# A change to a kernel

A Trainium2 kernel in raw Bass. Each change is traced through the code before it is run; then its result is given, and at the end why.

## The inputs

From the reference program:

~~~python
kernel_name = 'mk_gnn_resnorm_d1_gnn_r8_9a40d8'
~~~

The reference program's inputs, by name, type and shape:

~~~text
x: float32 [6250, 128]
src: int32 [100000]
dst: int32 [100000]
edge_type_6: int32 [100000]
node_type_3: int32 [6250]
L0_gnn_Wk: float32 [5, 3, 128, 128]
L0_gnn_Wq: float32 [5, 3, 128, 128]
L0_gnn_Wv: float32 [5, 3, 128, 128]
L0_gnn_Wa: float32 [5, 3, 128, 128]
L0_gnn_rel_pri: float32 [5, 4, 6]
L0_gnn_rel_att: float32 [5, 4, 6, 32, 32]
L0_gnn_rel_msg: float32 [5, 4, 6, 32, 32]
L0_gnn_skip: float32 [5, 3]
~~~

## The kernel

This version passes the check below. Parts that the changes do not touch are left out, as marked.

~~~python
from contextlib import ExitStack
import concourse.bass as bass
from concourse import mybir
F32 = mybir.dt.float32
BF16 = mybir.dt.bfloat16
I32 = mybir.dt.int32
ALU = mybir.AluOpType
ACT = mybir.ActivationFunctionType
AX = mybir.AxisListType.X
P = 128
N, E, D, H, HD = 6250, 100000, 128, 4, 32
NT, ET, L = 3, 6, 5
TILES = -(-N // P)
LAST = N - (TILES - 1) * P
CHUNKS = -(-E // P)
CB = -(-CHUNKS // P)
STEPS = CHUNKS + TILES - 1
QUADS = -(-STEPS // 4)
SP_ = 4 * QUADS
BS, BQ = 32, 8
BLOCKS = QUADS // BQ
assert BLOCKS * BQ == QUADS and BS * H == P and BS == 4 * BQ
RING = 2 * BQ
LAG = BQ + 4
ITERS = (QUADS - 2 * RING) // RING
assert QUADS == 2 * RING + ITERS * RING
TU = 8
TN = 13
TNS = -(-TILES // TN)
assert TN >= 8
TITERS = (TILES - 1 - 2 * TU) // TU
assert TILES == 2 * TU + TITERS * TU + 1
ROW = 2 * D
AW = D + H
BIG = 1.5e38
NO_DST = 30000.0
EPS = 1e-5
R4 = D // 32
def gnn(nc, x, src, dst, etype, ntype, Wk, Wq, Wv, Wa, pri, att, msg, skip, out):
    table = nc.dram_tensor("table", (TILES * P * ET, ROW), F32, kind="Internal").ap()
    table_tiles = table.rearrange("(t p e) c -> t p (e c)", p=P, e=ET)
    with ExitStack() as ctx:
        def sb(name, shape, dt=F32):
            return ctx.enter_context(nc.sbuf_tensor(name, shape, dt))
        def sem(name):
            return ctx.enter_context(nc.semaphore(name))
        ps = ctx.enter_context(nc.psum_tensor("ps", [P, 8, 512], F32))
        psf = ps[:].rearrange("p b c -> p (b c)")
        ident = sb("ident", [P, P])
# ... lines 50 to 69 left out
        tmask = sb("tmask", [P, TILES, NT])
        alpha = sb("alpha", [P, L, TILES])
# ... lines 72 to 74 left out
        wq = sb("wq", [P, NT, D])
        wv = sb("wv", [P, NT, D])
        wa = sb("wa", [P, NT, D])
        attw = sb("attw", [P, ET, D])
        msgw = sb("msgw", [P, ET, D])
        priw = sb("priw", [P, H, ET])
        h = sb("h", [P, TILES, D])
        qn = sb("qn", [P, TILES, D])
        acc_ = sb("acc", [P, TILES + 1, AW])
        acc = acc_[:, 0:TILES, :]
# ... lines 85 to 105 left out
        off = [0]
        def carve(*shape):
            n = 1
            for v in shape:
                n *= v
            v = flat[:, off[0]:off[0] + n]
            off[0] += n
            assert off[0] <= RING * 4 * ROW
            return v
        tab = carve(2, ET * ROW).rearrange("p (b e c) -> p b e c", b=2, e=ET)
        hm = carve(2, NT * D).rearrange("p (b t c) -> p b t c", b=2, t=NT)
        hmT = carve(2, NT * D).rearrange("p (b t c) -> p b t c", b=2, t=NT)
        kvT = carve(2, 2 * D).rearrange("p (b t c) -> p b t c", b=2, t=2)
        rden = carve(TILES, H).rearrange("p (t c) -> p t c", c=H)
        s_load = sem("graph_loaded")
        s_x = sem("x_loaded")
        s_pool0 = sem("constants_ready")
        s_pre = sem("prepare_dve")
        s_prepe = sem("prepare_pe")
        s_w = sem("weights_loaded")
        s_wa = sem("wa_loaded")
        s_phase = sem("phase_ends")
        s_held = sem("waits_held")
        s_hm = sem("masked_ready")
        s_tr = sem("transposed")
        s_hmT = sem("masked_transposed")
        s_kvq = sem("kvq_done")
        s_kvT = sem("kv_copied")
        s_qn = sem("q_copied")
        s_tabp = sem("table_products")
        s_tabk = sem("table_k_half")
        s_tabv = sem("table_v_half")
        s_tabst = [sem(f"table_stored{i}") for i in range(2)]
        s_hn = sem("normalised")
        s_g = sem("wa_product")
        s_h = sem("h_updated")
        s_gath = [sem(f"gathered{i}") for i in range(RING)]
# ... lines 143 to 157 left out
        def positions(eng, body):
            for k in range(RING):
                body(k, k, 0, k // BQ)
            with eng.Fori(0, ITERS) as it:
                for k in range(RING):
                    body(it * RING + (RING + k), k, it + 1, it * 2 + (2 + k // BQ))
            for q in range(QUADS - RING, QUADS + LAG + 1):
                body(q, q % RING, q // RING, q // BQ)
        def tiles(eng, body):
            for k in range(TU):
                body(k, k % 2, k // 2)
            with eng.Fori(0, TITERS) as it:
                for k in range(TU):
                    body(it * TU + (TU + k), k % 2, it * (TU // 2) + (TU + k) // 2)
            for k in range(TILES - TU - 1, TILES):
                body(k, k % 2, k // 2)
        def stores_before(l, b, pair):
            return (l * (TILES - TILES // 2 if b == 0 else TILES // 2) + pair) * 16
        def at(i, n=1):
            return bass.ds(i, n)
        def tiles_of(q, engine):
            _, ts = nc.values_load_multi_w_load_instructions(
                tile_of[0:1, at(4 * q, 4)], engines=[engine], min_val=0, max_val=TILES - 1,
                skip_runtime_bounds_check_because="a step's tile counts the tiles 1..TILES-1 that began before it")
            return ts
        def is_first(v, n=1):
            return isinstance(v, int) and v < n
        def beyond(v, total=QUADS):
            return isinstance(v, int) and v >= total
        def summed(q):
            a = q - LAG
            return None if is_first(a, 0) or beyond(a) else a
        def piece(slot, n):
            k = slot % BQ
            return (None, None) if k > 3 or is_first(n) or beyond(n - 1, BLOCKS) else (k, n - 1)
        def is_last(v, total):
            return isinstance(v, int) and v == total - 1
        def hold(eng, semaphore, value):
            eng.wait_ge(semaphore, value)
            eng.sem_inc(s_held, 1)
        def end_phase(eng, number):
            eng.drain().then_inc(s_phase, 1)
            hold(eng, s_phase, 5 * number)
        PER = 3
        def number(l, k):
            return 2 + l * PER + k
        def layers(eng, edges_, output_, project_, last=None):
            end_phase(eng, 1)
            project_(0, 0)
            end_phase(eng, 2)
            def one(l):
                edges_(l)
                end_phase(eng, number(l, 1))
                output_(l)
                end_phase(eng, number(l, 2))
            with eng.Fori(0, L - 1) as l:
                one(l)
                project_(l + 1, 1)
                end_phase(eng, number(l, 3))
            one(L - 1)
            if last:
                last()
        def tr_base(l, out_):
            return l * (2 * TILES) + (TILES if out_ else 0)
        SM = 4
# ... lines 223 to 229 left out
        def prep_arrays():
            return ((dst_f.rearrange("p (k c) -> p k c", k=CB), 0),
                    (idx_f.rearrange("p (k c) -> p k c", k=CB), 1))
        def prep_sel(kb):
            return flat[:, 1024 + kb * SP_:1024 + (kb + 1) * SP_]
        def prep_dst():
            return step_dst
        block = ctx.enter_context(nc.Block())
        @block.sync
        def _(sp):
# ... lines 240 to 261 left out
            sp.dma_start(h[:, 0:TILES - 1, :], x[0:(TILES - 1) * P, :].rearrange("(t p) c -> p t c", p=P)
                         ).then_inc(s_x, 16)
            sp.dma_start(h[0:LAST, TILES - 1, :], x[(TILES - 1) * P:N, :]).then_inc(s_x, 16)
            sp.wait_ge(s_x, 32)
            def weights(l):
                for w, d in ((wk, Wk), (wq, Wq), (wv, Wv)):
                    for r in range(R4):
                        sp.dma_start(w[32 * r:32 * r + 32, :, :],
                                     d[at(l), :, r:D:R4, :].rearrange("l t i o -> (l i) t o")).then_inc(s_w, 16)
                for w, d in ((attw, att), (msgw, msg)):
                    for hh in range(H):
                        a, b = HD * hh, HD * hh + HD
                        sp.dma_start(w[a:b, :, a:b],
                                     d[at(l), hh, :, :, :].rearrange("l t i o -> (l i) t o")).then_inc(s_w, 16)
                sp.dma_start(priw[:], pri[at(l), :, :].broadcast_to((P, H, ET))).then_inc(s_w, 16)
            WN = 16 * (3 * R4 + 2 * H + 1)
            def wa_load(l):
                for r in range(R4):
                    sp.dma_start(wa[32 * r:32 * r + 32, :, :],
                                 Wa[at(l), :, r:D:R4, :].rearrange("l t i o -> (l i) t o")).then_inc(s_wa, 16)
            def edges_(l):
                wa_load(l)
                hold(sp, s_wa, l * (16 * R4) + 16 * R4)
                if not isinstance(l, int):
                    weights(l + 1)
                    hold(sp, s_w, l * WN + 2 * WN)
            def project_(l, later):
                def body(t, b, pair):
                    hold(sp, s_tabk, l * TILES + t + 1)
                    hold(sp, s_tabv, l * TILES + t + 1)
                    sp.dma_start(table_tiles[at(t), :, :].rearrange("t p c -> (t p) c"),
                                 tab[:, b].rearrange("p e c -> p (e c)")).then_inc(s_tabst[b], 16)
                tiles(sp, body)
                for b in range(2):
                    n = TILES - TILES // 2 if b == 0 else TILES // 2
                    hold(sp, s_tabst[b], l * (n * 16) + n * 16)
# ... lines 298 to 300 left out
            def last():
                xin = flat[:, 0:TILES * D].rearrange("p (t c) -> p t c", t=TILES)
                sp.dma_start(xin[:, 0:TILES - 1, :],
                             x[0:(TILES - 1) * P, :].rearrange("(t p) c -> p t c", p=P)).then_inc(s_x, 16)
                sp.dma_start(xin[0:LAST, TILES - 1, :], x[(TILES - 1) * P:N, :]).then_inc(s_x, 16)
                sp.wait_ge(s_h, L * TILES + 1)
                sp.dma_start(out[0:(TILES - 1) * P, :].rearrange("(t p) c -> p t c", p=P),
                             h[:, 0:TILES - 1, :]).then_inc(s_out, 16)
                sp.dma_start(out[(TILES - 1) * P:N, :], h[0:LAST, TILES - 1, :]).then_inc(s_out, 16)
                sp.wait_ge(s_out, 32)
            layers(sp, edges_, lambda l: None, project_, last)
        @block.gpsimd
        def _(pool):
            pool.memset(raw_dst[:, (CB - 1) * P:CB * P].bitcast(I32),
                        int(NO_DST)).then_inc(s_pool0, 1)
            pool.memset(raw_src[:, (CB - 1) * P:CB * P].bitcast(I32), 0)
            pool.memset(flat[:, (CB - 1) * P:CB * P].bitcast(I32), 0)
            pool.memset(attw[:], 0.0)
            pool.memset(msgw[:], 0.0)
            pool.memset(h[:, TILES - 1, :], 0.0)
            pool.memset(oh[:].rearrange("p a b c -> p (a b c)").bitcast(I32)[:, TILES - 1:TILES], 0)
            pool.drain().then_inc(s_pool0, 2)
# ... lines 323 to 330 left out
            pool.iota(iota_s, [[1, SP_]], base=0,
                      channel_multiplier=0, allow_small_or_imprecise_dtypes=True)
            pool.drain().then_inc(s_pool0, 1)
            def masked(source, t, b):
                pool.tensor_tensor(
                    hm[:, b].rearrange("p t (r i) -> p t r i", r=R4),
                    source.rearrange("p (t i r) -> p t r i", t=1, r=R4).broadcast_to((P, NT, R4, 32)),
                    tmask[:, at(t), :].rearrange("p a (t r i) -> p (a t) r i", r=1, i=1
                                                 ).broadcast_to((P, NT, R4, 32)), ALU.mult)
            def edges_(l):
                def body(q, slot, use, n):
                    if beyond(q):
                        return
                    if not is_first(q, RING):
                        hold(pool, s_wm, l * QUADS + q - (RING - 1))
                    half = slot // BQ
                    if is_first(q):
                        pool.tensor_copy(idx_now[:], idx[:, 0:2 * BS].rearrange("p (a c) -> p a c", a=2))
                        pool.drain()
                    if slot % BQ == 0 and not is_first(q, RING):
                        hold(pool, s_idx, l * (BLOCKS - 2) + n - 1)
                    for j in range(4):
                        c = 4 * (slot % BQ) + j
                        pool.indirect_dma_start(
                            out=rows[:, slot, j, :], out_offset=None, in_=table,
                            in_offset=bass.IndirectOffsetOnAxis(ap=idx_now[:, half, c:c + 1], axis=0)
                        ).then_inc(s_gath[slot], 16)
                positions(pool, body)
            def output_(l):
                def body(t, b, pair):
                    if is_first(t):
                        hold(pool, s_hn, l * TNS + 1)
                    elif not is_first(t, TU) and b == 0:
                        hold(pool, s_hn, l * TNS + TNS)
                    if not is_first(t, 2):
                        hold(pool, s_tr, tr_base(l, 1) + t - 1)
                    masked(acc[:, at(t), 0:D].rearrange("p a c -> p (a c)"), t, b)
                    pool.drain().then_inc(s_hm, 1)
                tiles(pool, body)
            def project_(l, later):
                def body(t, b, pair):
                    if not is_first(t, 2):
                        hold(pool, s_tr, tr_base(l, 0) + t - 1)
                    masked(h[:, at(t), :].rearrange("p a b -> p (a b)"), t, b)
                    pool.drain().then_inc(s_hm, 1)
                tiles(pool, body)
            layers(pool, edges_, output_, project_)
        @block.tensor
        def _(pe):
# ... lines 380 to 409 left out
                if a == 0:
                    pe.matmul(ps[:, 7, 0:BLOCKS], prod[:, 1, P:2 * P], dloc[:, 0:BLOCKS * BS:BS], start=True, stop=True)
                pe.drain().then_inc(s_prepe, 1)
            def turn(l, out_):
                def go(t, b):
                    pe.wait_ge(s_hm, tr_base(l, out_) + t + 1)
                    if not is_first(t, 2):
                        pe.wait_ge(s_hmT, tr_base(l, out_) + t - 1)
                    for t3 in range(NT):
                        last = pe.transpose(ps[:, b, t3 * P:(t3 + 1) * P], hm[:, b, t3, :], ident[:])
                    last.then_inc(s_tr, 1)
                return go
            def project_(l, later):
                go = turn(l, 0)
                def products(t, b):
                    if not is_first(t):
                        pe.wait_ge(s_kvT, l * TILES + t)
                    if not is_first(t, 2):
                        pe.wait_ge(s_tabk, l * TILES + t - 1)
                        pe.wait_ge(s_tabv, l * TILES + t - 1)
                    o = 1 - b
                    for a, w in enumerate((attw, msgw)):
                        for k in range(2):
                            last = pe.matmul(ps[:, 4 + 2 * a + k, 0:3 * D], kvT[:, o, a, :],
                                             w[:, 3 * k:3 * k + 3, :].rearrange("p e c -> p (e c)"),
                                             start=True, stop=True)
                    last.then_inc(s_tabp, 1)
                def body(t, b, pair):
                    if is_first(t):
                        go(0, 0)
                    if not is_last(t, TILES):
                        go(t + 1, 1 - b)
                    pe.wait_ge(s_hmT, tr_base(l, 0) + t + 1)
                    if not is_first(t, 2):
                        pe.wait_ge(s_kvT, l * TILES + t - 1)
                        pe.wait_ge(s_qn, l * TILES + t - 1)
                    for a, w in enumerate((wk, wv)):
                        for t3 in range(NT):
                            pe.matmul(ps[:, 2 + b, a * P:(a + 1) * P], w[:, t3, :], hmT[:, b, t3, :],
                                      start=(t3 == 0), stop=(t3 == NT - 1))
                    for t3 in range(NT):
                        last = pe.matmul(ps[:, 2 + b, 2 * P:3 * P], hmT[:, b, t3, :], wq[:, t3, :],
                                         start=(t3 == 0), stop=(t3 == NT - 1))
                    last.then_inc(s_kvq, 1)
                    if not is_first(t):
                        products(t, b)
                    if is_last(t, TILES):
                        products(t + 1, 1 - b)
                tiles(pe, body)
            def output_(l):
                go = turn(l, 1)
                def body(t, b, pair):
                    if is_first(t):
                        go(0, 0)
                    if not is_last(t, TILES):
                        go(t + 1, 1 - b)
                    pe.wait_ge(s_hmT, tr_base(l, 1) + t + 1)
                    if not is_first(t, 2):
                        pe.wait_ge(s_h, l * TILES + t - 1)
                    for t3 in range(NT):
                        last = pe.matmul(ps[:, 2 + b, 0:D], hmT[:, b, t3, :], wa[:, t3, :],
                                         start=(t3 == 0), stop=(t3 == NT - 1))
                    last.then_inc(s_g, 1)
                tiles(pe, body)
            def edges_(l):
                def turn_onehot(q, b, pair):
                    pe.wait_ge(s_oh[b], l * (QUADS // 2) + pair + 1)
                    if not is_first(q):
                        pe.wait_ge(s_ohT, l * QUADS + q)
                    pb = ps[:, 0, :].bitcast(BF16)
                    for j in range(4):
                        last = pe.transpose(pb[:, j * P:(j + 1) * P], oh[:, b, j, :], identb[:])
                    last.then_inc(s_ohp, 1)
# ... lines 483 to 502 left out
                def body(q, slot, use, n):
                    b = slot % 2
                    if is_first(q):
                        turn_onehot(0, 0, 0)
                    if not beyond(q + 1):
                        turn_onehot(q + 1, 1 - b, use * (RING // 2) + (slot + 1) // 2)
                    if not beyond(q):
                        ts = tiles_of(q, mybir.EngineType.PE)
                        pe.wait_ge(s_ohT, l * QUADS + q + 1)
                        if not is_first(q, 2):
                            pe.wait_ge(s_dot, l * QUADS + q - 1)
                        for j in range(4):
                            last = pe.matmul(ps[:, 2 + b, j * P:(j + 1) * P], ohT[:, b, j, :],
                                             qn[:, at(ts[j]), :].rearrange("p a c -> p (a c)"),
                                             start=True, stop=True)
                        last.then_inc(s_qe, 1)
                    a = summed(q)
                    if a is not None:
                        ta = tiles_of(a, mybir.EngineType.PE)
                        pe.wait_ge(s_ohf, l * QUADS + a + 1)
                        pe.wait_ge(s_wm, l * QUADS + a + 1)
                        if not is_first(a, 2):
                            pe.wait_ge(s_add, l * QUADS + a - 1)
                        for i in range(2):
                            bank = ps[:, 4 + 2 * b + i, :]
                            pe.matmul(bank[:, AW:2 * AW], identb[:], zeros[:], start=True, stop=True)
                            pe.matmul(bank[:, 0:AW], ohf[:, b, 2 * i, :], wmsg[:, b, 2 * i, :],
                                      start=False, stop=True, skip_group_check=True)
                            on = nc.s_assert_within(
                                ta[2 * i + 1] - ta[2 * i], 0, 1,
                                skip_runtime_bounds_check_because="a step moves on by one tile at most")
                            last = pe.matmul(bank[:, at(on * AW, AW)],
                                             ohf[:, b, 2 * i + 1, :], wmsg[:, b, 2 * i + 1, :],
                                             start=False, stop=True, skip_group_check=True)
                        last.then_inc(s_agg, 1)
                    k, m = piece(slot, n)
                    if k is not None:
                        softmax_piece(k, m, 1 - slot // BQ)
                positions(pe, body)
            layers(pe, edges_, output_, project_)
        @block.scalar
        def _(act):
            def copied(l, out_):
                def body(t, b, pair):
                    act.wait_ge(s_tr, tr_base(l, out_) + t + 1)
                    if not is_first(t, 2):
                        act.wait_ge(s_g if out_ else s_kvq, l * TILES + t - 1)
                    act.copy(hmT[:, b].rearrange("p a c -> p (a c)"), ps[:, b, 0:NT * P]).then_inc(s_hmT, 1)
                return body
            def project_(l, later):
                turned = copied(l, 0)
                def v_half(t, b, pair):
                    act.wait_ge(s_tabp, l * TILES + t + 1)
                    if not is_first(t, 2):
                        act.wait_ge(s_tabst[b], stores_before(l, b, pair))
                    act.copy(tab[:, b, :, D:ROW].rearrange("p (k e) c -> p k e c", k=2),
                             ps[:, 6:8, 0:3 * D].rearrange("p k (e c) -> p k e c", e=3)).then_inc(s_tabv, 1)
                def body(t, b, pair):
                    if is_first(t):
                        turned(0, 0, 0)
                    if not is_last(t, TILES):
                        turned(t + 1, 1 - b, None)
                    act.wait_ge(s_kvq, l * TILES + t + 1)
                    if not is_first(t, 2):
                        act.wait_ge(s_tabp, l * TILES + t - 1)
                    act.copy(kvT[:, b].rearrange("p a c -> p (a c)"), ps[:, 2 + b, 0:2 * P]).then_inc(s_kvT, 1)
                    if not is_first(t):
                        v_half(t - 1, 1 - b, pair - 1 + b)
                    if is_last(t, TILES):
                        v_half(t, b, pair)
                tiles(act, body)
            def edges_(l):
                squares = prod[:, 1, :].bitcast(BF16).rearrange("p (u c) -> p u c", u=2)
                def onehot(out_, q, b, turn, used=None):
                    if isinstance(q, int):
                        act.drain()
                    for j in range(4):
                        act.activation(squares[:, turn % 2, j * P:(j + 1) * P], iota_n[:], ACT.Square,
                                       bias=dloc[:, at(4 * q + j)], scale=-1.0)
                    act.drain()
                    if used is not None:
                        act.wait_ge(s_agg, used)
                    return act.activation(out_[:, b].rearrange("p s c -> p (s c)"), squares[:, turn % 2, :],
                                          ACT.Relu, bias=ones[:, 0:1], scale=-1.0)
                def body(q, slot, use, n):
                    b = slot % 2
                    turn = 3 * (slot // 2)
                    if is_first(q):
                        onehot(oh, 0, 0, 1).then_inc(s_oh[0], 1)
                    if not beyond(q):
                        act.wait_ge(s_ohp, l * QUADS + q + 1)
                        if not is_first(q, 2):
                            act.wait_ge(s_qe, l * QUADS + q - 1)
                        act.copy(ohT[:, b].rearrange("p s c -> p (s c)"),
                                 ps[:, 0, :].bitcast(BF16)[:, 0:4 * P]).then_inc(s_ohT, 1)
                    k, m = piece(slot, n)
                    if k == 3:
                        act.wait_ge(s_smd, l * (SM * BLOCKS) + SM * m + 3)
                        act.activation(fade4[:, 1, :], fade4[:, 0, :], ACT.Exp)
                        act.activation(aT[:], aT[:], ACT.Exp).then_inc(s_sme, 1)
                    if b == 0 and not beyond(q + 2):
                        onehot(oh, q + 2, b, turn).then_inc(s_oh[b], 1)
                    a = summed(q + 1)
                    if a is not None:
                        onehot(ohf, a, 1 - b, turn + 1 + b, None if is_first(a, 2) else l * QUADS + a - 1).then_inc(s_ohf, 1)
                positions(act, body)
            act.wait_ge(s_load, 16 * 12)
            act.activation(beta[:, :, 0:NT], alpha[:, :, 0:NT], ACT.Exp, scale=-1.0).then_inc(s_act, 1)
            def last():
                act.wait_ge(s_smd, L * SM * BLOCKS + 1)
                act.activation(prod[:, 0, 0:TILES], prod[:, 1, 0:TILES], ACT.Sqrt).then_inc(s_act, 1)
            layers(act, edges_, lambda l: tiles(act, copied(l, 1)), project_, last)
        @block.vector
        def _(dve):
            f2 = "p a b c -> p (a b c)"
# ... lines 618 to 652 left out
            def two(v):
                return v.rearrange("p (k c) -> p k c", k=2)
# ... lines 655 to 667 left out
            def repeated(v):
                return v[:, 0:4 * QUADS].rearrange("p (s h) -> p s h", h=1).broadcast_to((P, 4 * QUADS, H))
# ... lines 670 to 676 left out
            def to_cap(o, v):
                return dve.tensor_scalar(o, v, 2 * BIG, -BIG, ALU.mult, ALU.add)
# ... lines 679 to 694 left out
            def by_block(v):
                return v[:, 0:4 * QUADS].rearrange("p (n s) -> p n s", s=BS)
            dve.tensor_tensor(join_fwd[:, :, 1:BS + 1], by_block(one), by_block(join), ALU.min)
            dve.tensor_tensor(join_bwd[:], one, join[:, 1:SP_ + 1], ALU.min)
            NB = BLOCKS * P
# ... lines 700 to 741 left out
            dve.tensor_scalar(beta[:], alpha[:], -1.0, 1.0, ALU.mult, ALU.add)
            def project_(l, later):
                dve.tensor_scalar(priw[:], priw[:], float(HD) ** -0.5, None, ALU.mult)
                dve.drain()
                def k_half(t, b, pair):
                    dve.wait_ge(s_tabp, l * TILES + t + 1)
                    if not is_first(t, 2):
                        dve.wait_ge(s_tabst[b], stores_before(l, b, pair))
                    for k in range(2):
                        last = dve.tensor_tensor(
                            tab[:, b, 3 * k:3 * k + 3, 0:D].rearrange("p e (h c) -> p e h c", h=H),
                            ps[:, 4 + k, 0:3 * D].rearrange("p (e h c) -> p e h c", e=3, h=H),
                            priw[:, :, 3 * k:3 * k + 3].rearrange("p h (e c) -> p e h c", c=1
                                                                 ).broadcast_to((P, 3, H, HD)), ALU.mult)
                    last.then_inc(s_tabk, 1)
                def body(t, b, pair):
                    dve.wait_ge(s_kvq, l * TILES + t + 1)
                    dve.wait_ge(s_kvT, l * TILES + t + 1)
                    dve.tensor_copy(qn[:, at(t), :].rearrange("p a c -> p (a c)"),
                                    ps[:, 2 + b, 2 * P:3 * P]).then_inc(s_qn, 1)
                    if not is_first(t):
                        k_half(t - 1, 1 - b, pair - 1 + b)
                    if is_last(t, TILES):
                        k_half(t, b, pair)
                tiles(dve, body)
            def output_(l):
                dve.tensor_scalar(rden, acc[:, :, D:AW], 0.5, None, ALU.max)
                dve.drain()
                dve.reciprocal(rden, rden)
                dve.drain()
                for a in range(0, TILES, TN):
                    z = min(a + TN, TILES)
                    rows_ = acc[:, a:z, 0:D].rearrange("p t (h c) -> p t h c", h=H)
                    dve.tensor_tensor(rows_, rows_,
                                      rden[:, a:z, :].rearrange("p t (h c) -> p t h c", c=1
                                                                ).broadcast_to((P, z - a, H, HD)),
                                      ALU.mult).then_inc(s_hn, 1)
                dve.tensor_tensor(h[:], h[:], beta[:, at(l), :].rearrange("p a (t c) -> p (a t) c", c=1
                                                                          ).broadcast_to((P, TILES, D)), ALU.mult)
                dve.drain()
                def body(t, b, pair):
                    hrow = h[:, at(t), :].rearrange("p a c -> p (a c)")
                    dve.wait_ge(s_g, l * TILES + t + 1)
                    dve.scalar_tensor_tensor(out=hrow, in0=ps[:, 2 + b, 0:D],
                                             scalar=alpha[:, at(l), at(t)].rearrange("p a b -> p (a b)"),
                                             in1=hrow, op0=ALU.mult, op1=ALU.add).then_inc(s_h, 1)
                tiles(dve, body)
            def edges_(l):
                def onehot(q, b):
                    for j in range(4):
                        last = dve.tensor_scalar(oh[:, b, j, :], iota_nb[:], dloc[:, at(4 * q + j)], None,
                                                 ALU.is_equal)
                    return last
                def softmax_piece(k, n, par):
                    g = l * (SM * BLOCKS) + SM * n
                    def maxima():
                        dve.tensor_tensor_scan(mT[:], seg_now[:, 0:P], mT[:], -BIG, ALU.min, ALU.max)
                        dve.drain()
                        dve.tensor_tensor_scan(mT[:, ::-1], seg_now[:, 1:P + 1][:, ::-1], mT[:, ::-1], -BIG,
                                               ALU.min, ALU.max)
                        dve.drain()
# ... lines 803 to 875 left out
                    def add_window(i):
                        if c is not None:
                            window = acc_[:, at(ts[2 * i], 2), :].rearrange("p a c -> p (a c)")
                            dve.tensor_tensor(window, window, ps[:, 4 + 2 * (1 - b) + i, 0:2 * AW], ALU.add)
# ... lines 880 to 911 left out
            def last():
                xin = flat[:, 0:TILES * D].rearrange("p (t c) -> p t c", t=TILES)
                stat = prod[:, 1, 0:TILES]
                bc = stat.rearrange("p (t c) -> p t c", c=1).broadcast_to((P, TILES, D))
                dve.wait_ge(s_x, 64)
                dve.tensor_tensor(h[:, 0:TILES - 1, :], h[:, 0:TILES - 1, :], xin[:, 0:TILES - 1, :], ALU.add)
                dve.tensor_tensor(h[0:LAST, TILES - 1, :], h[0:LAST, TILES - 1, :], xin[0:LAST, TILES - 1, :], ALU.add)
                dve.drain()
                dve.tensor_reduce(stat, h[:], AX, ALU.add)
                dve.drain()
                dve.tensor_scalar(stat, stat, 1.0 / D, None, ALU.mult)
                dve.drain()
                dve.tensor_tensor(h[:], h[:], bc, ALU.subtract)
                dve.drain()
                dve.tensor_tensor(acc[:, :, 0:D], h[:], h[:], ALU.mult)
                dve.drain()
                dve.tensor_reduce(stat, acc[:, :, 0:D], AX, ALU.add)
                dve.drain()
                dve.tensor_scalar(stat, stat, 1.0 / D, EPS, ALU.mult, ALU.add)
                dve.drain().then_inc(s_smd, 1)
                dve.wait_ge(s_act, 2)
                dve.reciprocal(stat, prod[:, 0, 0:TILES])
                dve.drain()
                dve.tensor_tensor(h[:], h[:], bc, ALU.mult)
                dve.drain().then_inc(s_h, 1)
            layers(dve, edges_, output_, project_, last)
_INS = ['x', 'src', 'dst', 'edge_type_6', 'node_type_3', 'L0_gnn_Wk', 'L0_gnn_Wq', 'L0_gnn_Wv', 'L0_gnn_Wa',
        'L0_gnn_rel_pri', 'L0_gnn_rel_att', 'L0_gnn_rel_msg', 'L0_gnn_skip']
def kernel(**inputs):
# ... lines 941 to 946 left out
    for name in _INS:
        a = _np.ascontiguousarray(inputs[name])
        arrays[f"in_{name}"] = a
        args.append(nc.dram_tensor(f"in_{name}", a.shape, _mybir.dt.from_np(a.dtype), kind="ExternalInput").ap())
    args.append(nc.dram_tensor("out_0", (N, D), _mybir.dt.float32, kind="ExternalOutput").ap())
# ... lines 952 to 955 left out
~~~

## The check

Each version is built for the chip and then run in the instruction-level simulator with its race detector on. The run must end, and the outputs must be finite and agree with the reference within bounds. A version can fail by a data race, a semaphore race, a deadlock, NaN or inf, wrong values, a read of memory that it has not written, or a refusal by the build. The simulator fills memory that was never written with NaN and refuses most reads of bytes that still belong to an earlier tile.

## Change 1, to the kernel above

~~~diff
--- before.py
+++ after.py
@@ -25,9 +25,6 @@
 ITERS = (QUADS - 2 * RING) // RING
 assert QUADS == 2 * RING + ITERS * RING
 TU = 8
-TN = 13
-TNS = -(-TILES // TN)
-assert TN >= 8
 TITERS = (TILES - 1 - 2 * TU) // TU
 assert TILES == 2 * TU + TITERS * TU + 1
 ROW = 2 * D
@@ -75,8 +72,8 @@
         wq = sb("wq", [P, NT, D])
         wv = sb("wv", [P, NT, D])
         wa = sb("wa", [P, NT, D])
-        attw = sb("attw", [P, ET, D])
-        msgw = sb("msgw", [P, ET, D])
+        attw = sb("attw", [P, ET, HD])
+        msgw = sb("msgw", [P, ET, HD])
         priw = sb("priw", [P, H, ET])
         h = sb("h", [P, TILES, D])
         qn = sb("qn", [P, TILES, D])
@@ -113,10 +110,13 @@
             assert off[0] <= RING * 4 * ROW
             return v
         tab = carve(2, ET * ROW).rearrange("p (b e c) -> p b e c", b=2, e=ET)
-        hm = carve(2, NT * D).rearrange("p (b t c) -> p b t c", b=2, t=NT)
         hmT = carve(2, NT * D).rearrange("p (b t c) -> p b t c", b=2, t=NT)
         kvT = carve(2, 2 * D).rearrange("p (b t c) -> p b t c", b=2, t=2)
+        staged = carve(2, D).rearrange("p (b c) -> p b c", b=2)
+        aggT = carve(2, D).rearrange("p (b c) -> p b c", b=2)
         rden = carve(TILES, H).rearrange("p (t c) -> p t c", c=H)
+        share = carve(TILES, NT).rearrange("p (t c) -> p t c", c=NT)
+        type_row = carve(TILES, P)
         s_load = sem("graph_loaded")
         s_x = sem("x_loaded")
         s_pool0 = sem("constants_ready")
@@ -126,7 +126,8 @@
         s_wa = sem("wa_loaded")
         s_phase = sem("phase_ends")
         s_held = sem("waits_held")
-        s_hm = sem("masked_ready")
+        s_types = sem("types_loaded")
+        s_hm = sem("staged_ready")
         s_tr = sem("transposed")
         s_hmT = sem("masked_transposed")
         s_kvq = sem("kvq_done")
@@ -136,7 +137,7 @@
         s_tabk = sem("table_k_half")
         s_tabv = sem("table_v_half")
         s_tabst = [sem(f"table_stored{i}") for i in range(2)]
-        s_hn = sem("normalised")
+        s_hn = sem("denominators_ready")
         s_g = sem("wa_product")
         s_h = sem("h_updated")
         s_gath = [sem(f"gathered{i}") for i in range(RING)]
@@ -265,27 +266,36 @@
             sp.wait_ge(s_x, 32)
             def weights(l):
                 for w, d in ((wk, Wk), (wq, Wq), (wv, Wv)):
-                    for r in range(R4):
-                        sp.dma_start(w[32 * r:32 * r + 32, :, :],
-                                     d[at(l), :, r:D:R4, :].rearrange("l t i o -> (l i) t o")).then_inc(s_w, 16)
-                for w, d in ((attw, att), (msgw, msg)):
-                    for hh in range(H):
-                        a, b = HD * hh, HD * hh + HD
-                        sp.dma_start(w[a:b, :, a:b],
+                    sp.dma_start(w[:], d[at(l), :, :, :].rearrange("l t i o -> (l i) t o")).then_inc(s_w, 16)
+                for hh in range(H):
+                    a, b = HD * hh, HD * hh + HD
+                    for w, d in ((attw, att), (msgw, msg)):
+                        sp.dma_start(w[a:b, :, :],
                                      d[at(l), hh, :, :, :].rearrange("l t i o -> (l i) t o")).then_inc(s_w, 16)
                 sp.dma_start(priw[:], pri[at(l), :, :].broadcast_to((P, H, ET))).then_inc(s_w, 16)
-            WN = 16 * (3 * R4 + 2 * H + 1)
+            WN = 16 * (3 + 2 * H + 1)
             def wa_load(l):
-                for r in range(R4):
-                    sp.dma_start(wa[32 * r:32 * r + 32, :, :],
-                                 Wa[at(l), :, r:D:R4, :].rearrange("l t i o -> (l i) t o")).then_inc(s_wa, 16)
+                sp.dma_start(wa[:], Wa[at(l), :, :, :].rearrange("l t i o -> (l i) t o")).then_inc(s_wa, 16)
+            def types_load():
+                whole = (TILES - 1) * P
+                sp.dma_start(type_row[:, 0:whole].bitcast(I32),
+                             ntype[0:whole].rearrange("(o n) -> o n", o=1).broadcast_to((P, whole))
+                             ).then_inc(s_types, 16)
+                sp.dma_start(type_row[:, whole:N].bitcast(I32),
+                             ntype[whole:N].rearrange("(o n) -> o n", o=1).broadcast_to((P, LAST))
+                             ).then_inc(s_types, 16)
             def edges_(l):
                 wa_load(l)
-                hold(sp, s_wa, l * (16 * R4) + 16 * R4)
+                hold(sp, s_wa, l * 16 + 16)
                 if not isinstance(l, int):
                     weights(l + 1)
                     hold(sp, s_w, l * WN + 2 * WN)
+            def output_(l):
+                if not isinstance(l, int):
+                    types_load()
             def project_(l, later):
+                if not later:
+                    types_load()
                 def body(t, b, pair):
                     hold(sp, s_tabk, l * TILES + t + 1)
                     hold(sp, s_tabv, l * TILES + t + 1)
@@ -308,15 +318,13 @@
                              h[:, 0:TILES - 1, :]).then_inc(s_out, 16)
                 sp.dma_start(out[(TILES - 1) * P:N, :], h[0:LAST, TILES - 1, :]).then_inc(s_out, 16)
                 sp.wait_ge(s_out, 32)
-            layers(sp, edges_, lambda l: None, project_, last)
+            layers(sp, edges_, output_, project_, last)
         @block.gpsimd
         def _(pool):
             pool.memset(raw_dst[:, (CB - 1) * P:CB * P].bitcast(I32),
                         int(NO_DST)).then_inc(s_pool0, 1)
             pool.memset(raw_src[:, (CB - 1) * P:CB * P].bitcast(I32), 0)
             pool.memset(flat[:, (CB - 1) * P:CB * P].bitcast(I32), 0)
-            pool.memset(attw[:], 0.0)
-            pool.memset(msgw[:], 0.0)
             pool.memset(h[:, TILES - 1, :], 0.0)
             pool.memset(oh[:].rearrange("p a b c -> p (a b c)").bitcast(I32)[:, TILES - 1:TILES], 0)
             pool.drain().then_inc(s_pool0, 2)
@@ -331,12 +339,6 @@
             pool.iota(iota_s, [[1, SP_]], base=0,
                       channel_multiplier=0, allow_small_or_imprecise_dtypes=True)
             pool.drain().then_inc(s_pool0, 1)
-            def masked(source, t, b):
-                pool.tensor_tensor(
-                    hm[:, b].rearrange("p t (r i) -> p t r i", r=R4),
-                    source.rearrange("p (t i r) -> p t r i", t=1, r=R4).broadcast_to((P, NT, R4, 32)),
-                    tmask[:, at(t), :].rearrange("p a (t r i) -> p (a t) r i", r=1, i=1
-                                                 ).broadcast_to((P, NT, R4, 32)), ALU.mult)
             def edges_(l):
                 def body(q, slot, use, n):
                     if beyond(q):
@@ -357,21 +359,21 @@
                         ).then_inc(s_gath[slot], 16)
                 positions(pool, body)
             def output_(l):
+                hold(pool, s_hn, l + 1)
                 def body(t, b, pair):
-                    if is_first(t):
-                        hold(pool, s_hn, l * TNS + 1)
-                    elif not is_first(t, TU) and b == 0:
-                        hold(pool, s_hn, l * TNS + TNS)
                     if not is_first(t, 2):
                         hold(pool, s_tr, tr_base(l, 1) + t - 1)
-                    masked(acc[:, at(t), 0:D].rearrange("p a c -> p (a c)"), t, b)
+                    pool.tensor_tensor(staged[:, b, :].rearrange("p (h c) -> p h c", h=H),
+                                       acc[:, at(t), 0:D].rearrange("p a (h c) -> p (a h) c", h=H),
+                                       rden[:, at(t), :].rearrange("p a (h c) -> p (a h) c", c=1
+                                                                   ).broadcast_to((P, H, HD)), ALU.mult)
                     pool.drain().then_inc(s_hm, 1)
                 tiles(pool, body)
             def project_(l, later):
                 def body(t, b, pair):
                     if not is_first(t, 2):
                         hold(pool, s_tr, tr_base(l, 0) + t - 1)
-                    masked(h[:, at(t), :].rearrange("p a b -> p (a b)"), t, b)
+                    pool.tensor_copy(staged[:, b, :], h[:, at(t), :].rearrange("p a c -> p (a c)"))
                     pool.drain().then_inc(s_hm, 1)
                 tiles(pool, body)
             layers(pool, edges_, output_, project_)
@@ -410,29 +412,25 @@
                 if a == 0:
                     pe.matmul(ps[:, 7, 0:BLOCKS], prod[:, 1, P:2 * P], dloc[:, 0:BLOCKS * BS:BS], start=True, stop=True)
                 pe.drain().then_inc(s_prepe, 1)
-            def turn(l, out_):
+            def project_(l, later):
                 def go(t, b):
-                    pe.wait_ge(s_hm, tr_base(l, out_) + t + 1)
-                    if not is_first(t, 2):
-                        pe.wait_ge(s_hmT, tr_base(l, out_) + t - 1)
-                    for t3 in range(NT):
-                        last = pe.transpose(ps[:, b, t3 * P:(t3 + 1) * P], hm[:, b, t3, :], ident[:])
-                    last.then_inc(s_tr, 1)
-                return go
-            def project_(l, later):
-                go = turn(l, 0)
+                    if not is_first(t, 2):
+                        pe.wait_ge(s_hmT, tr_base(l, 0) + t - 1)
+                    pe.wait_ge(s_hm, tr_base(l, 0) + t + 1)
+                    pe.transpose(ps[:, b, 0:P], staged[:, b, :], ident[:]).then_inc(s_tr, 1)
                 def products(t, b):
-                    if not is_first(t):
-                        pe.wait_ge(s_kvT, l * TILES + t)
+                    o = 1 - b
+                    pe.wait_ge(s_kvT, l * TILES + t)
                     if not is_first(t, 2):
                         pe.wait_ge(s_tabk, l * TILES + t - 1)
                         pe.wait_ge(s_tabv, l * TILES + t - 1)
-                    o = 1 - b
-                    for a, w in enumerate((attw, msgw)):
-                        for k in range(2):
-                            last = pe.matmul(ps[:, 4 + 2 * a + k, 0:3 * D], kvT[:, o, a, :],
-                                             w[:, 3 * k:3 * k + 3, :].rearrange("p e c -> p (e c)"),
-                                             start=True, stop=True)
+                    for hh, a, bank, side in ((0, 0, 4, 0), (1, 0, 5, 0), (2, 1, 6, 1), (3, 1, 7, 1),
+                                              (2, 0, 4, 1), (3, 0, 5, 1), (0, 1, 6, 0), (1, 1, 7, 0)):
+                        w = (attw, msgw)[a]
+                        last = pe.matmul(ps[:, bank, side * ET * HD:(side + 1) * ET * HD],
+                                         kvT[HD * hh:HD * hh + HD, o, a, :],
+                                         w[HD * hh:HD * hh + HD, :, :].rearrange("p e c -> p (e c)"),
+                                         start=True, stop=True)
                     last.then_inc(s_tabp, 1)
                 def body(t, b, pair):
                     if is_first(t):
@@ -457,7 +455,11 @@
                         products(t + 1, 1 - b)
                 tiles(pe, body)
             def output_(l):
-                go = turn(l, 1)
+                def go(t, b):
+                    if not is_first(t, 2):
+                        pe.wait_ge(s_hmT, tr_base(l, 1) + t - 1)
+                    pe.wait_ge(s_hm, tr_base(l, 1) + t + 1)
+                    pe.transpose(ps[:, b, 0:P], staged[:, b, :], ident[:]).then_inc(s_tr, 1)
                 def body(t, b, pair):
                     if is_first(t):
                         go(0, 0)
@@ -466,10 +468,8 @@
                     pe.wait_ge(s_hmT, tr_base(l, 1) + t + 1)
                     if not is_first(t, 2):
                         pe.wait_ge(s_h, l * TILES + t - 1)
-                    for t3 in range(NT):
-                        last = pe.matmul(ps[:, 2 + b, 0:D], hmT[:, b, t3, :], wa[:, t3, :],
-                                         start=(t3 == 0), stop=(t3 == NT - 1))
-                    last.then_inc(s_g, 1)
+                    pe.matmul(ps[:, 2 + b, 0:NT * D], aggT[:, b, :], wa[:].rearrange("p t c -> p (t c)"),
+                              start=True, stop=True).then_inc(s_g, 1)
                 tiles(pe, body)
             def edges_(l):
                 def turn_onehot(q, b, pair):
@@ -542,34 +542,33 @@
             layers(pe, edges_, output_, project_)
         @block.scalar
         def _(act):
-            def copied(l, out_):
-                def body(t, b, pair):
-                    act.wait_ge(s_tr, tr_base(l, out_) + t + 1)
-                    if not is_first(t, 2):
-                        act.wait_ge(s_g if out_ else s_kvq, l * TILES + t - 1)
-                    act.copy(hmT[:, b].rearrange("p a c -> p (a c)"), ps[:, b, 0:NT * P]).then_inc(s_hmT, 1)
-                return body
             def project_(l, later):
-                turned = copied(l, 0)
                 def v_half(t, b, pair):
                     act.wait_ge(s_tabp, l * TILES + t + 1)
                     if not is_first(t, 2):
                         act.wait_ge(s_tabst[b], stores_before(l, b, pair))
-                    act.copy(tab[:, b, :, D:ROW].rearrange("p (k e) c -> p k e c", k=2),
-                             ps[:, 6:8, 0:3 * D].rearrange("p k (e c) -> p k e c", e=3)).then_inc(s_tabv, 1)
+                    for a in range(2):
+                        last = act.copy(tab[:, b, :, D + 2 * a * HD:D + 2 * (a + 1) * HD].rearrange("p e (h c) -> p h e c", h=2),
+                                        ps[:, 6:8, a * ET * HD:(a + 1) * ET * HD].rearrange("p h (e c) -> p h e c", e=ET))
+                    last.then_inc(s_tabv, 1)
                 def body(t, b, pair):
-                    if is_first(t):
-                        turned(0, 0, 0)
-                    if not is_last(t, TILES):
-                        turned(t + 1, 1 - b, None)
                     act.wait_ge(s_kvq, l * TILES + t + 1)
                     if not is_first(t, 2):
                         act.wait_ge(s_tabp, l * TILES + t - 1)
                     act.copy(kvT[:, b].rearrange("p a c -> p (a c)"), ps[:, 2 + b, 0:2 * P]).then_inc(s_kvT, 1)
+                    act.copy(qn[:, at(t), :].rearrange("p a c -> p (a c)"),
+                             ps[:, 2 + b, 2 * P:3 * P]).then_inc(s_qn, 1)
                     if not is_first(t):
                         v_half(t - 1, 1 - b, pair - 1 + b)
                     if is_last(t, TILES):
                         v_half(t, b, pair)
+                tiles(act, body)
+            def output_(l):
+                def body(t, b, pair):
+                    act.wait_ge(s_tr, tr_base(l, 1) + t + 1)
+                    if not is_first(t, 2):
+                        act.wait_ge(s_g, l * TILES + t - 1)
+                    act.copy(aggT[:, b, :], ps[:, b, 0:P]).then_inc(s_hmT, 1)
                 tiles(act, body)
             def edges_(l):
                 squares = prod[:, 1, :].bitcast(BF16).rearrange("p (u c) -> p u c", u=2)
@@ -611,7 +610,7 @@
             def last():
                 act.wait_ge(s_smd, L * SM * BLOCKS + 1)
                 act.activation(prod[:, 0, 0:TILES], prod[:, 1, 0:TILES], ACT.Sqrt).then_inc(s_act, 1)
-            layers(act, edges_, lambda l: tiles(act, copied(l, 1)), project_, last)
+            layers(act, edges_, output_, project_, last)
         @block.vector
         def _(dve):
             f2 = "p a b c -> p (a b c)"
@@ -742,23 +741,34 @@
             dve.tensor_scalar(beta[:], alpha[:], -1.0, 1.0, ALU.mult, ALU.add)
             def project_(l, later):
                 dve.tensor_scalar(priw[:], priw[:], float(HD) ** -0.5, None, ALU.mult)
-                dve.drain()
+                dve.memset(type_row[:, N:TILES * P].bitcast(I32), 0)
+                dve.drain()
+                hold(dve, s_types, l * 32 + 32)
+                def masked(t, b):
+                    dve.wait_ge(s_tr, tr_base(l, 0) + t + 1)
+                    if not is_first(t, 2):
+                        dve.wait_ge(s_kvq, l * TILES + t - 1)
+                    types = type_row[:, at(t * P, P)].bitcast(I32)
+                    for t3 in range(NT):
+                        last = dve.scalar_tensor_tensor(out=hmT[:, b, t3, :], in0=types, scalar=float(t3),
+                                                        in1=ps[:, b, 0:P], op0=ALU.is_equal, op1=ALU.mult)
+                    last.then_inc(s_hmT, 1)
                 def k_half(t, b, pair):
                     dve.wait_ge(s_tabp, l * TILES + t + 1)
                     if not is_first(t, 2):
                         dve.wait_ge(s_tabst[b], stores_before(l, b, pair))
-                    for k in range(2):
+                    for a in range(2):
                         last = dve.tensor_tensor(
-                            tab[:, b, 3 * k:3 * k + 3, 0:D].rearrange("p e (h c) -> p e h c", h=H),
-                            ps[:, 4 + k, 0:3 * D].rearrange("p (e h c) -> p e h c", e=3, h=H),
-                            priw[:, :, 3 * k:3 * k + 3].rearrange("p h (e c) -> p e h c", c=1
-                                                                 ).broadcast_to((P, 3, H, HD)), ALU.mult)
+                            tab[:, b, :, 2 * a * HD:2 * (a + 1) * HD].rearrange("p e (h c) -> p h e c", h=2),
+                            ps[:, 4:6, a * ET * HD:(a + 1) * ET * HD].rearrange("p h (e c) -> p h e c", e=ET),
+                            priw[:, 2 * a:2 * a + 2, :].rearrange("p h (e c) -> p h e c", c=1
+                                                                  ).broadcast_to((P, 2, ET, HD)), ALU.mult)
                     last.then_inc(s_tabk, 1)
                 def body(t, b, pair):
-                    dve.wait_ge(s_kvq, l * TILES + t + 1)
-                    dve.wait_ge(s_kvT, l * TILES + t + 1)
-                    dve.tensor_copy(qn[:, at(t), :].rearrange("p a c -> p (a c)"),
-                                    ps[:, 2 + b, 2 * P:3 * P]).then_inc(s_qn, 1)
+                    if is_first(t):
+                        masked(0, 0)
+                    if not is_last(t, TILES):
+                        masked(t + 1, 1 - b)
                     if not is_first(t):
                         k_half(t - 1, 1 - b, pair - 1 + b)
                     if is_last(t, TILES):
@@ -766,25 +776,25 @@
                 tiles(dve, body)
             def output_(l):
                 dve.tensor_scalar(rden, acc[:, :, D:AW], 0.5, None, ALU.max)
+                dve.tensor_tensor(share, tmask[:], alpha[:, at(l), :].rearrange("p a (t c) -> p (a t) c", c=1
+                                                                                ).broadcast_to((P, TILES, NT)),
+                                  ALU.mult)
                 dve.drain()
                 dve.reciprocal(rden, rden)
-                dve.drain()
-                for a in range(0, TILES, TN):
-                    z = min(a + TN, TILES)
-                    rows_ = acc[:, a:z, 0:D].rearrange("p t (h c) -> p t h c", h=H)
-                    dve.tensor_tensor(rows_, rows_,
-                                      rden[:, a:z, :].rearrange("p t (h c) -> p t h c", c=1
-                                                                ).broadcast_to((P, z - a, H, HD)),
-                                      ALU.mult).then_inc(s_hn, 1)
+                dve.drain().then_inc(s_hn, 1)
                 dve.tensor_tensor(h[:], h[:], beta[:, at(l), :].rearrange("p a (t c) -> p (a t) c", c=1
                                                                           ).broadcast_to((P, TILES, D)), ALU.mult)
                 dve.drain()
                 def body(t, b, pair):
                     hrow = h[:, at(t), :].rearrange("p a c -> p (a c)")
                     dve.wait_ge(s_g, l * TILES + t + 1)
-                    dve.scalar_tensor_tensor(out=hrow, in0=ps[:, 2 + b, 0:D],
-                                             scalar=alpha[:, at(l), at(t)].rearrange("p a b -> p (a b)"),
-                                             in1=hrow, op0=ALU.mult, op1=ALU.add).then_inc(s_h, 1)
+                    for t3 in range(NT):
+                        last = dve.scalar_tensor_tensor(out=hrow, in0=ps[:, 2 + b, t3 * D:(t3 + 1) * D],
+                                                        scalar=share[:, at(t), t3:t3 + 1].rearrange("p a b -> p (a b)"),
+                                                        in1=hrow, op0=ALU.mult, op1=ALU.add)
+                        if t3 < NT - 1:
+                            dve.drain()
+                    last.then_inc(s_h, 1)
                 tiles(dve, body)
             def edges_(l):
                 def onehot(q, b):
~~~

### Trace

**Step 1. Inventory, in diff order.**
- `TN`, `TNS` and their assert go.
- `attw`, `msgw` shrink to `[P, ET, HD]`.
- The carve of `flat` loses `hm` and gains `staged`, `aggT`, `share`, `type_row`.
- `s_types` is new. `s_hm` and `s_hn` keep their names with new text.
- SP: whole-weight DMAs, a new `WN`, one `wa` DMA, `types_load`, an `output_`.
- Pool: two memsets and `masked` go. Project copies `h` to `staged`; output multiplies `acc` by `rden`.
- PE: one transpose per tile into bank `b`; eight K=32 products in banks 4 to 7; one 384-column `wa` product.
- ACT: `v_half` by sides; takes over the `qn` copy; output copies `aggT`.
- DVE: masks after the transpose, `k_half` by sides, `share`, three updates per tile.

**Step 2. Space and aliasing in `flat`.** TILES = 49, LAST = 106. Words: 3072 + 768 + 512 + 256 + 256 + 196 + 147 + 6272 = 11479, against `RING * 4 * ROW` = 16384. Could the longer carve hit live gather rows? The types are loaded in project 0 or in output l, and `edges_` is separated from both by `end_phase`, where every engine drains and waits for 5 times the number. The assert holds. The definitions between `acc` and `carve` are partly left out.

**Step 3. Who fills `type_row`?** Columns 0:6144 and 6144:6250 come from two DMAs, and 6250:6272 from `dve.memset(type_row[:, N:TILES * P].bitcast(I32), 0)` with a drain after it. Each load adds 32. Project 0 waits for 32. Output 0 loads again, giving 64, and project 1 waits for 1*32+32 = 64. Output 3 brings 160, and project 4 waits for 160. Output 4 has an int `l`, so it loads nothing, and `xin` in `last` meets no stray DMA. Two DMAs share one semaphore, but only their full total is awaited, which is the Trainium skill's condition (DMA: Bandwidth & Descriptors). The columns are disjoint from the memset and from `share`.

**Step 4. Weights.** Formerly `masked` permuted channels as (r i) and the weights used `r:D:R4`. Both permutations go in all of `wk`, `wq`, `wv`, `wa`. `WN` = 16*(3+8+1) = 192, and `weights` issues 3+8+1 DMAs. `hold(sp, s_w, l * WN + 2 * WN)` at l=0 waits for 384, two loads. `wa` adds 16 per layer against `l * 16 + 16`. Every row of the smaller `attw` is written: four heads of 32 partitions. The removed memsets served only off-diagonal blocks that no longer exist. The first wait for weights is left out.

**Step 5. Project chain on banks 0 and 1.** Pool t=2 waits `s_tr` ≥ 1, so the transpose of tile 0 has read `staged[0]`. PE `go(2,0)` waits `s_hmT` ≥ 1 (DVE has read bank 0) and `s_hm` ≥ 3. DVE `masked(2,0)` waits `s_tr` ≥ 3, and `s_kvq` ≥ 1 before overwriting `hmT[0]`. PE at t=2 waits `s_hmT` ≥ 3. At t=48 there is no `go(49)` and no `masked(49)`, by `is_last` on both sides. `ps[:, b, 0:P]` is channel by node, and `types` holds node types along the free axis on every partition, so `is_equal` then `mult` masks the right columns. One PSUM input per instruction is legal on the Vector engine.

**Step 6. Does DVE's new order close a cycle?** At t, DVE does `masked(t+1)`, then `k_half(t-1)`. PE at t does `go(t+1)`, kvq(t), `products(t)`. `masked(t+1)` needs kvq of tile t-1, from PE's body t-1. `products(t)` needs `s_tabk` ≥ t-1, from `k_half(t-2)` in DVE's body t-1, which needs `products(t-1)`. ACT's body t-1 copies `kvT` before `v_half(t-2)`. Every arrow goes to an earlier body or an earlier line. At the end `products(49, 1)` waits `s_kvT` ≥ 49, which ACT's body 48 gives before its last `v_half`. No cycle.

**Step 7. Banks 2 and 3, and `kvT`.** ACT now reads both pieces of bank `2 + b`. PE waits `s_kvT` and `s_qn` ≥ t-1 before reuse, so both reads of tile t-2 are done. `kvT[b]` is rewritten after `s_tabp` ≥ t-1, the products of tile t-2. DVE no longer touches these banks in project, so its removed `s_kvT` wait has nothing left to guard.

**Step 8. Row-tiled products.** Operands start at partitions 0, 32, 64, 96 on both sides, legal row positions. Each output is 192 columns; side 1 ends at 384. The Trainium skill (PSUM) warns that different row tiles must not write one bank at once. Bank 4 is written by head 0 first and by head 2 fifth. Can they overlap? Head 2's bank-4 product follows head 2's own bank-6 product in the same row group, so it cannot stream until that one has. Matmuls start and end in program order (TensorE page), so head 0's earlier product has ended by then. Bank 5: heads 1, 3, with (3, bank 7) between. Bank 6: heads 2, 0, and bank 7: heads 3, 1; before head 0's bank-6 product comes (2, bank 4), which itself follows (2, bank 6). Before head 1's bank-7 product comes (3, bank 5), after (3, bank 7). No overlap. `start=True` on side 1 clears only bits, and side 0 is complete.

**Step 9. Table layout.** Side a of bank 4+h holds head 2a+h: head 2 is (4, side 1), head 3 is (5, side 1). `k_half` writes columns 64a to 64a+63, viewed as `p h e c`, scaled by `priw[:, 2a:2a+2, :]`. For messages, heads 0 and 1 sit in side 0 of banks 6 and 7, heads 2 and 3 in side 1, matching ACT. DVE reads 4:6 and ACT 6:8, after `s_tabp`; PE waits for both before rewriting.

**Step 10. Output.** `s_hn` rises once per layer, on the drain after the reciprocal; Pool waits `l + 1`. Pool's operands are all SBUF. ACT t=2 waits `s_g` ≥ 1 before rewriting `aggT[0]`; PE waits `s_hmT` (base 49 above project) and `s_h` ≥ t-1 before bank `2 + b`. `share` is written before a drain. The three updates of `hrow` are separated by `dve.drain()`, and `s_h` rises on the third. Summing `share[t3]` times the three column groups equals the former masked sum times `alpha`. `acc` is no longer normalised in place; its reset lies in unseen lines, and its printed later use in `last` overwrites columns 0:D first.

**Step 11. Weighing.** No fault was met. The riskiest new access is the pair of row tiles sharing a bank in `products`; the tuple order `(0, 0, 4, 0) … (2, 1, 6, 1) … (2, 0, 4, 1)` closes it, with program-order completion. Some doubt stays about the int32 operand beside fp32 PSUM and the left-out lines. The forecast is a pass.

Verdict before the run: it passes the check (chance of passing: 82 in 100).

### Result

The version failed with a data race.

~~~text
PsumBankConflict: PSUM bank conflict (core 0): PE WRITE(ps) and the earlier PE WRITE(ps) both use PSUM bank 4, partitions 0-31, and nothing orders them: the earlier instruction is PE instruction #110 and engine PE is only synchronized with PE instructions through #99. PSUM collision: two Tensor Engine matmuls from different row tiles (stationary operands at SBUF partitions 0 and 64, tiling mode 32x128) write the same PSUM bank quadrant (partitions 0-127 and 0-127) without ordering. The PE array runs different row tiles of one tiling mode concurrently; on trn2 this is NRT error 1004 (PSUM_COLLISION) at 4 or more fp32 columns per matmul and silently wrong sums at 1-2 columns.
Prior Instruction I-3298 :  PE Matmult wait:S[kv_copied]>=1 out=[dt.float32@ps_set+2048:[[4096, 128], [1, 192]]] in=[dt.float32@attw_set:[[192, 32], [1, 192]], dt.float32@rows_set+3840:[[16384, 32], [1, 128]]] start_tensor_calc=True stop_tensor_calc=True tile_size=(32, 128) tile_position=(0, 0) 
Current Instruction I-3302 :  PE Matmult out=[dt.float32@ps_set+2240:[[4096, 128], [1, 192]]] in=[dt.float32@attw_set+12288:[[192, 32], [1, 192]], dt.float32@rows_set+1052416:[[16384, 32], [1, 128]]] start_tensor_calc=True stop_tensor_calc=True tile_size=(32, 128) tile_position=(64, 0) 
~~~

## Trying a fix

The message names two PE writes of bank 4: the earlier, I-3298 (PE instruction #110), is head 0 at tile_position (0, 0); the current one, I-3302, is head 2 at (64, 0). PE is synchronised only through #99. In `products` the tuple order puts `(2, 0, 4, 1)` fifth, after `(0, 0, 4, 0)`, with no wait between. Different row tiles may run together, so queue order does not protect their shared bank, even at disjoint columns. The new eight-product loop set this off. Banks 5, 6 and 7 repeat it with heads 1/3, 2/0 and 3/1. A repair can make the fifth product wait for completion of the fourth, which covers all four pairs. Giving each head its own bank would instead make ACT and DVE read the same banks.

~~~diff
--- before.py
+++ after.py
@@ -135,4 +135,5 @@
         s_qn = sem("q_copied")
         s_tabp = sem("table_products")
+        s_tabh = sem("table_first_sides")
         s_tabk = sem("table_k_half")
         s_tabv = sem("table_v_half")
@@ -427,4 +428,7 @@
                     for hh, a, bank, side in ((0, 0, 4, 0), (1, 0, 5, 0), (2, 1, 6, 1), (3, 1, 7, 1),
                                               (2, 0, 4, 1), (3, 0, 5, 1), (0, 1, 6, 0), (1, 1, 7, 0)):
+                        if (hh, a) == (2, 0):
+                            last.then_inc(s_tabh, 1)
+                            pe.wait_ge(s_tabh, l * TILES + t)
                         w = (attw, msgw)[a]
                         last = pe.matmul(ps[:, bank, side * ET * HD:(side + 1) * ET * HD],
~~~

The fourth product raises `s_tabh` and the fifth waits for it, so the first writes of banks 4 to 7 are finished before any second one. `products` runs for t = 1 to 49, one increment each, so layer l reaches exactly `l * TILES + t`, and the increment precedes its wait. The next tile is held by `s_tabk` and `s_tabv`. The remaining risk is a later fault that this early stop hid, such as the int32 mask operand or an unseen line. Chance of passing: 84 in 100.

The patched version gave wrong values.

~~~text
output 0 (6250, 128): relative error 6.975e-02 (under 2e-2 is asked for); farthest at (2889, 13): -2.2399284839630127 for 2.579310655593872
~~~

### A second try, on top of the first

The first fault is gone: the bank conflict no longer appears, and wrong values that it hid now show. Relative error is 6.975e-02, yet (2889, 13) changes sign, so likely a few nodes are badly off rather than all slightly. Recounting layouts, counts and masks gives the same mathematics. What the change altered is the contraction order: `masked` placed channel 4i + r on partition 32r + i, with weight rows `r:D:R4` to match, and both were dropped. fp32 sums then round differently, which likely flips near-tied attention scores over five layers. Step 4 saw the permutation go and took it as neutral. A repair must restore it on both sides: in `staged` twice, and in `wk`, `wq`, `wv`, `wa` with their counts.

~~~diff
--- before.py
+++ after.py
@@ -268,5 +268,7 @@
             def weights(l):
                 for w, d in ((wk, Wk), (wq, Wq), (wv, Wv)):
-                    sp.dma_start(w[:], d[at(l), :, :, :].rearrange("l t i o -> (l i) t o")).then_inc(s_w, 16)
+                    for r in range(R4):
+                        sp.dma_start(w[32 * r:32 * r + 32, :, :],
+                                     d[at(l), :, r:D:R4, :].rearrange("l t i o -> (l i) t o")).then_inc(s_w, 16)
                 for hh in range(H):
                     a, b = HD * hh, HD * hh + HD
@@ -275,7 +277,9 @@
                                      d[at(l), hh, :, :, :].rearrange("l t i o -> (l i) t o")).then_inc(s_w, 16)
                 sp.dma_start(priw[:], pri[at(l), :, :].broadcast_to((P, H, ET))).then_inc(s_w, 16)
-            WN = 16 * (3 + 2 * H + 1)
+            WN = 16 * (3 * R4 + 2 * H + 1)
             def wa_load(l):
-                sp.dma_start(wa[:], Wa[at(l), :, :, :].rearrange("l t i o -> (l i) t o")).then_inc(s_wa, 16)
+                for r in range(R4):
+                    sp.dma_start(wa[32 * r:32 * r + 32, :, :],
+                                 Wa[at(l), :, r:D:R4, :].rearrange("l t i o -> (l i) t o")).then_inc(s_wa, 16)
             def types_load():
                 whole = (TILES - 1) * P
@@ -288,5 +292,5 @@
             def edges_(l):
                 wa_load(l)
-                hold(sp, s_wa, l * 16 + 16)
+                hold(sp, s_wa, l * (16 * R4) + 16 * R4)
                 if not isinstance(l, int):
                     weights(l + 1)
@@ -365,8 +369,9 @@
                     if not is_first(t, 2):
                         hold(pool, s_tr, tr_base(l, 1) + t - 1)
-                    pool.tensor_tensor(staged[:, b, :].rearrange("p (h c) -> p h c", h=H),
-                                       acc[:, at(t), 0:D].rearrange("p a (h c) -> p (a h) c", h=H),
-                                       rden[:, at(t), :].rearrange("p a (h c) -> p (a h) c", c=1
-                                                                   ).broadcast_to((P, H, HD)), ALU.mult)
+                    pool.tensor_tensor(staged[:, b, :].rearrange("p (r h j) -> p h j r", r=R4, h=H),
+                                       acc[:, at(t), 0:D].rearrange("p a c -> p (a c)"
+                                                                    ).rearrange("p (h j r) -> p h j r", h=H, r=R4),
+                                       rden[:, at(t), :].rearrange("p a (h j r) -> p (a h) j r", j=1, r=1
+                                                                   ).broadcast_to((P, H, HD // R4, R4)), ALU.mult)
                     pool.drain().then_inc(s_hm, 1)
                 tiles(pool, body)
@@ -375,5 +380,6 @@
                     if not is_first(t, 2):
                         hold(pool, s_tr, tr_base(l, 0) + t - 1)
-                    pool.tensor_copy(staged[:, b, :], h[:, at(t), :].rearrange("p a c -> p (a c)"))
+                    pool.tensor_copy(staged[:, b, :].rearrange("p (r i) -> p r i", r=R4),
+                                     h[:, at(t), :].rearrange("p a c -> p (a c)").rearrange("p (i r) -> p r i", r=R4))
                     pool.drain().then_inc(s_hm, 1)
                 tiles(pool, body)
~~~

Channel 4i + r again meets its weight row on partition 32r + i, in project and in output, so the long contractions regain the passing kernel's order. `WN` becomes 16 * 21 = 336 for 21 loads, and `wa` adds 64 per layer against a wait of 64 more. Pool's output views stay at four dimensions. The doubt is the cause itself: rounding order is inferred from equal mathematics, and a wrong value in left-out lines or in the int32 mask would survive. Chance of passing: 66 in 100.

The patched version passed the check.

The first run confirms that the wait on `s_tabh` removes the bank conflict; it cures that fault and gives up overlap between the first four products and the last four. The second confirms that the permuted order, restored as one patch, brings the values within bounds. It gives up the whole-weight DMAs. Flipped near-tied scores were not observed and rest partly on left-out softmax lines. The patched version was not run on a chip.

## Why change 1 failed

The deciding rule is on the Trainium skill's PSUM page: different row tiles may not access one PSUM bank at the same time, the ISA cannot forbid it, and software must synchronise them. Before the change each product used `kvT[:, o, a, :]`, all 128 rows, and wrote its own bank, so there were no row tiles to keep apart.

A chip would be harmed if the two writes overlap, by error 1004 at this width; whether the three products between them always prevent that was not run on a chip.

The second fault is one of rounding. An fp32 sum depends on the order of its terms, so moving channels to other partitions, on data and weights alike, keeps the mathematics and may still change the result. The run that restored the old channel order in `staged` and in the four weight tensors came back within bounds; besides the order, only the number of weight DMAs and the counts that go with it changed. By what path so small a difference grew past 2e-2 was not shown.

The trace in hindsight. Step 8 went wrong. It found the pair and the rule, then closed the case with "so it cannot stream until that one has" and "head 0's earlier product has ended by then". Having streamed is not having completed: the TensorE page says that the drain of one matmul overlaps the fill of the next. Head 2's bank-6 product may also run beside head 0's, since row tiles are concurrent. Program-order completion bounds when the fifth product ends, not when its writes begin, so it does not replace the synchronisation that the PSUM page leaves to software. Step 11 repeated the error by letting the tuple order close the risk.

Step 8's closing remark that side 0 is complete when side 1 starts fits the issue order of banks 4 and 5 only. The tuple writes side 1 first in banks 6 and 7, which does no harm, since no product accumulates.

Step 4 recorded that both permutations go and checked that they match, which is right for the mathematics. It did not ask whether the check's bound leaves room for another order of summation. The `r:D:R4` loads took four DMAs where one would do, which was a hint that the order mattered. The patched version keeps that order and the one transpose per tile.

To carry over. When full-array matmuls are split into row tiles, list for each PSUM bank and 32-partition quadrant the stationary start partitions that write it; two different ones of one tiling mode, with neither a wait that covers the earlier write nor an explicit drain between them, are a conflict under this check, even with other matmuls of that mode in between and disjoint columns. When a change drops a permutation from both operands of a contraction, count the new order of summation as a change to the values, not as neutral.
